# A change to a kernel

A Trainium2 kernel in raw Bass. Each change is traced through the code before it is run; then its result is given, and at the end why.

## The inputs

From the reference program:

~~~python
kernel_name = 'mk_decoder_preln_d2_seqx_r4_8694d9'
~~~

The reference program's inputs, by name, type and shape:

~~~text
x: float32 [8, 256, 256]
ctx_2048: float32 [8, 256, 512]
mask_BxS2_fk1: float32 [8, 256]
mask_BxS2_if0: int32 [8, 256]
L0_attn_Wq: float32 [256, 256]
L0_attn_Wk: float32 [256, 256]
L0_attn_Wv: float32 [256, 256]
L0_attn_Wo: float32 [256, 256]
L0_attn_bo: float32 [256]
L0_xattn_W_src: float32 [512, 512]
L0_xattn_b_src: float32 [512]
L0_xattn_W_tgt: float32 [256, 256]
L0_xattn_b_tgt: float32 [256]
L0_xattn_W_out: float32 [256, 512]
L0_xattn_b_out: float32 [256]
L0_ffn_w_router: float32 [256, 8]
L0_ffn_b_router: float32 [8]
L0_ffn_w1: float32 [8, 256, 1024]
L0_ffn_b1: float32 [8, 1024]
L0_ffn_w2: float32 [8, 1024, 256]
L0_ffn_b2: float32 [8, 256]
L1_attn_Wq: float32 [256, 256]
L1_attn_Wk: float32 [256, 256]
L1_attn_Wv: float32 [256, 256]
L1_attn_Wo: float32 [256, 256]
L1_xattn_W_in: float32 [256, 256]
L1_xattn_b_in: float32 [256]
L1_xattn_g_res: float32 [256]
L1_xattn_g_init: float32 [512]
L1_ffn_gate_w: float32 [8, 256]
L1_ffn_gate_b: float32 [8]
L1_ffn_expert_w: float32 [8, 256, 256]
L1_ffn_expert_b: float32 [8, 256]
~~~

## The kernel

This version passes the check below. Parts that the changes do not touch are left out, as marked.

~~~python
from contextlib import ExitStack
import concourse.bass as bass
from concourse import mybir
F32 = mybir.dt.float32
BF16 = mybir.dt.bfloat16
I32 = mybir.dt.int32
U32 = mybir.dt.uint32
ALU = mybir.AluOpType
ACT = mybir.ActivationFunctionType
X = mybir.AxisListType.X
P = 128
NB = 8
S = 256
TB = S // P
D = 256
# ... lines 16 to 21 left out
F = 1024
FT = F // P
XH, XD = 8, 32
RH, RD = 16, 16
# ... lines 26 to 33 left out
        self.sem, self.per = sem, per
# ... lines 35 to 37 left out
class HalfSignal:
    def __init__(self, sems, per, first=0):
        self.sems, self.per, self.first = sems, per, first
    def __call__(self, b, j=None):
        i, h = b
        return self.sems[h], i * self.per + (self.first + (self.per if j is None else j))
class OwnSignal:
    def __init__(self, sem, per):
        self.sem, self.per = sem, per
# ... lines 47 to 50 left out
        self.sems, self.per = sems, per
# ... lines 52 to 55 left out
        for sem, count in [(s.sem, 2 * s.per)] if isinstance(s, OwnSignal) else [(x, s.per) for x in s.sems]:
# ... lines 57 to 61 left out
def decoder(nc, a):
    with ExitStack() as ctx:
        def sb(name, shape, dt=F32):
            return ctx.enter_context(nc.sbuf_tensor(name, shape, dt))
        def sem(name):
            return ctx.enter_context(nc.semaphore(name))
        g = {}
        bank = [[ctx.enter_context(nc.psum_tensor(f"bank{h}{k}", [P, 512], F32)) for k in range(4)]
                for h in range(2)]
# ... lines 71 to 77 left out
        for name, shape in (("qkv_w", [P, DT, 768]), ("attn_out_w", [P, DT, D]), ("win_w", [P, DT, D]),
                            ("gate_w", [P, DT, NE]), ("rope_cos", [P, TB, 512]), ("rope_sin", [P, TB, 512]),
                            ("b_in", [P, D]), ("gate_b", [P, NE]), ("g_res", [P, DT]),
# ... lines 81 to 83 left out
        for name, per, first in (("sent", 64, 32), ("p_in", 32, 0), ("got_in", 64, 0)):
            g[name] = HalfSignal([sem(f"{name}{h}") for h in range(2)], per, first)
# ... lines 86 to 101 left out
def norm_stats(dve, x, stats, mv, var, got, b, scale_add=(1.0, LN_EPS)):
    h = b[1]
    for t in range(TB):
        dve.bn_stats(stats[h][:, t, :], x(t)).then_inc(got["stats"].sem, 1)
    for t in range(TB):
        dve.wait_ge(*got["stats"](b, t + 1))
        dve.bn_aggr(mv[h][:, t, :], stats[h][:, t, :]).then_inc(got["mv"].sem, 1)
    dve.wait_ge(*got["mv"](b))
    dve.tensor_scalar(var[h][:, :], mv[h][:, :, 1], *scale_add, ALU.mult, ALU.add).then_inc(got["var"].sem, 1)
def norm_apply(dve, x, xn, mv, rstd, got, b):
    h = b[1]
    dve.wait_ge(*got["rstd"](b))
    for t in range(TB):
        dve.tensor_scalar(xn[h][:, t, :], x(t), mv[h][:, t, 0:1], rstd[h][:, t:t + 1],
                          ALU.subtract, ALU.mult).then_inc(got["xn"].sem, 1)
# ... lines 117 to 121 left out
def layer0(nc, a, g, used):
    with ExitStack() as ctx:
# ... lines 124 to 127 left out
        def sem(name):
            used.append(ctx.enter_context(nc.semaphore(name)))
            return used[-1]
        def sig(name, per):
            return Signal(sem(name), per)
        def turns(name, per):
            return HalfSignal([sem(f"{name}{h}") for h in range(2)], per)
# ... lines 135 to 146 left out
        bank, x_all = g["bank"], g["x_all"]
# ... lines 148 to 161 left out
        before = sb("before", [P, P])
# ... lines 163 to 165 left out
        mhalf = sb("mhalf", [P, TB])
# ... lines 167 to 203 left out
        s_const, s_x, s_cast = sem("layer0_constants_loaded"), sem("x_loaded"), sem("constants_cast")
        s_zero, s_set = sem("zeros_set"), sem("memsets_done")
        src_in = HalfSignal([sem(f"src_loaded{h}") for h in range(2)], 48)
# ... lines 207 to 232 left out
        def load(eng, out, src_ap, s, bc=False):
            eng.dma_start(out, src_ap.partition_broadcast(P) if bc else src_ap).then_inc(s, 16)
# ... lines 235 to 245 left out
        layer1_loads = [
# ... lines 247 to 251 left out
            (g["b_in"][:, :], a["L1_xattn_b_in"].partition_broadcast(P)), (g["gate_b"][:, :], a["L1_ffn_gate_b"].partition_broadcast(P)),
# ... lines 253 to 260 left out
        def _(sp):
            def load_src(n, h):
                sp.dma_start(src[h][:, :, :], a["ctxT"][bass.ds(n * DC, DC), :].rearrange("(c p) s -> p c s", p=P)).then_inc(src_in.sems[h], 16)
                sp.dma_start(mask_row[h][:, :], a["mask"][bass.ds(n * S, S)].partition_broadcast(P)).then_inc(src_in.sems[h], 16)
                sp.dma_start(mask_col[h][:, :], a["maskC"][:, bass.ds(n * TB, TB)]).then_inc(src_in.sems[h], 16)
            sp.dma_start(x_all[:, 0:4, :], x_tiles[:, 0:4, :]).then_inc(s_x, 16)
            for out, src_ap in const_loads[:8]:
                sp.dma_start(out, src_ap).then_inc(s_const, 16)
            for h in range(2):
                load_src(h, h)
            with sp.Fori(0, PAIRS - 1) as i:
                for h in range(2):
                    sp.wait_ge(*xq_r((i, h)))
                    sp.wait_ge(*xv_r((i, h)))
                    sp.wait_ge(*mb_r((i, h)))
                    load_src(i * 2 + (h + 2), h)
        @block.gpsimd
        def _(pool):
            pool.memset(zeros[:, :], 0.0).then_inc(s_zero, 1)
            pool.memset(mhalf[:, :], -0.5).then_inc(s_set, 1)
            pool.memset(onesb[:, :], 1.0).then_inc(s_set, 1)
            pool.memset(carry[:, :], 0.0).then_inc(s_set, 1)
            pool.iota(expert_ids[:, :, :], [[0, 4], [1, NE]], base=0, channel_multiplier=0,
                      allow_small_or_imprecise_dtypes=True).then_inc(s_set, 1)
            pool.wait_ge(s_zero, 1)
# ... lines 286 to 288 left out
            pool.wait_ge(s_set, 4)
            pool.wait_ge(s_const, n_const)
            pool.wait_ge(s_x, 64)
            def power(N, b):
                pool.wait_ge(*N["var"](b))
                pool.tensor_tensor(rstd[b[1]][:, :], var[b[1]][:, :], mhalf[:, :], ALU.pow).then_inc(N["rstd"].sem, 1)
            with pool.Fori(0, PAIRS) as i:
                B = [(i, 0), (i, 1)]
                for b in B:
                    power(N1, b)
                for b in B:
                    x = x_all[:, bass.ds(tile_of(b), TB), :]
                    pool.wait_ge(*N1["xn"](b))
                    pool.tensor_tensor(idle[:, 2 * 0 + b[1]:2 * 0 + b[1] + 1], mhalf[:, 0:1], mhalf[:, 0:1], ALU.add).then_inc(idle_r.sem, 1)
                    pool.tensor_tensor(x, x, lin_b[:, :].unsqueeze(1).broadcast_to([P, TB, D]), ALU.add).then_inc(xb1.sem, 1)
                for b in B:
                    power(N2, b)
                for b in B:
# ... lines 307 to 309 left out
                    for t in range(TB):
                        pool.tensor_tensor(xv[h][:, t, :], vb[h][:, t, :], mask_col[h][:, t:t + 1].broadcast_to([P, D]),
                                           ALU.mult).then_inc(xv_r.sem, 1)
                for b in B:
                    x = x_all[:, bass.ds(tile_of(b), TB), :]
                    pool.wait_ge(*N2["xn"](b))
                    pool.tensor_tensor(idle[:, 2 * 1 + b[1]:2 * 1 + b[1] + 1], mhalf[:, 0:1], mhalf[:, 0:1], ALU.add).then_inc(idle_r.sem, 1)
                    pool.tensor_tensor(x, x, out_b[:, :].unsqueeze(1).broadcast_to([P, TB, D]), ALU.add).then_inc(xb2.sem, 1)
                for b in B:
                    power(N3, b)
                for b in B:
                    h = b[1]
                    pool.wait_ge(*slot_r(b))
                    pool.wait_ge(sent.sems[0], sent.first)
                    pool.wait_ge(sent.sems[1], sent.first)
                    pool.tensor_tensor(idle[:, 2 * 2 + b[1]:2 * 2 + b[1] + 1], mhalf[:, 0:1], mhalf[:, 0:1], ALU.add).then_inc(idle_r.sem, 1)
# ... lines 326 to 335 left out
        def _(act):
            for q in range(1, 4):
                act.dma_start(x_all[:, 4 * q:4 * q + 4, :], x_tiles[:, 4 * q:4 * q + 4, :]).then_inc(s_x, 16)
            for out, src_ap in const_loads[8:]:
                act.dma_start(out, src_ap).then_inc(s_const, 16)
            act.wait_ge(s_const, n_const)
            act.activation(identb[:, :], identf[:, :], ACT.Copy).then_inc(s_cast, 1)
            act.activation(beforeb[:, :], before[:, :], ACT.Copy).then_inc(s_cast, 1)
            for out, src_ap in layer1_loads:
                act.dma_start(out, src_ap).then_inc(g["s_l1"], 16)
            def evac(out, psum, waits, done):
                for w in waits:
                    act.wait_ge(*w)
                act.activation(out, psum, ACT.Copy).then_inc(done, 1)
# ... lines 350 to 396 left out
        def _(pe):
            pe.wait_ge(s_const, n_const)
            pe.wait_ge(s_cast, 2)
            pe.wait_ge(s_set, 4)
            with pe.Fori(0, PAIRS) as i:
# ... lines 402 to 506 left out
                def values(b, ch):
# ... lines 508 to 512 left out
                    for j, s in [(j, s) for first in (0, 1) for s in range(TB) for j in (first, first + 2)]:
# ... lines 514 to 561 left out
        def _(dve):
            dve.wait_ge(s_x, 64)
            dve.wait_ge(s_const, n_const)
            dve.wait_ge(s_set, 4)
            with dve.Fori(0, PAIRS) as i:
# ... lines 567 to 602 left out
                for b in B:
# ... lines 604 to 607 left out
                    for t in range(TB):
                        dve.scalar_tensor_tensor(xt(b)(t), bank[h][1][:, t * D:(t + 1) * D], qrec[h][:, t:t + 1], xt(b)(t),
                                                 ALU.mult, ALU.add).then_inc(x1.sem, 1)
# ... lines 611 to 615 left out
                for b in B:
                    h = b[1]
                    dve.wait_ge(*xk_psum(b))
                    for c in range(DT):
                        dve.scalar_tensor_tensor(xk[h][:, c, :], bank[h][0][:, c * S:(c + 1) * S], key_b[:, c:c + 1], mask_row[h][:, :],
                                                 ALU.add, ALU.mult).then_inc(xk_r.sem, 1)
                    dve.wait_ge(*xv_psum(b))
                    dve.tensor_tensor(vb[h][:, :, :], bank[h][3][:, :].rearrange("p (t d) -> p t d", t=TB),
                                      val_b[:, :].unsqueeze(1).broadcast_to([P, TB, D]), ALU.add).then_inc(vb_r.sem, 1)
                for b in B:
                    h = b[1]
                    dve.wait_ge(*xq_psum(b))
                    for c in range(DT):
                        dve.scalar_tensor_tensor(xq[h][:, c, :], bank[h][1][:, c * S:(c + 1) * S], tgt_b[:, c:c + 1], mask_row[h][:, :],
                                                 ALU.add, ALU.mult).then_inc(xq_r.sem, 1)
# ... lines 631 to 657 left out
                for b in B:
# ... lines 659 to 662 left out
                    dve.tensor_tensor(x, bank[h][1][:, :].rearrange("p (t d) -> p t d", t=TB), x, ALU.add).then_inc(x2.sem, TB)
# ... lines 664 to 669 left out
                for b in B:
                    h = b[1]
                    dve.wait_ge(*lg_psum(b))
                    dve.tensor_tensor(logit[h][:, :, :], bank[h][2][:, 0:TB * NE].rearrange("p (t e) -> p t e", t=TB),
                                      router_b[:, :].unsqueeze(1).broadcast_to([P, TB, NE]), ALU.add).then_inc(lg_r.sem, 1)
# ... lines 675 to 689 left out
                    dve.tensor_tensor(ohb[h][:, :, :], oneh[h][:, :, 0, :], oneh[h][:, :, 1, :], ALU.add).then_inc(ohb_r.sem, 1)
                for b in B:
                    h = b[1]
                    dve.wait_ge(*cnt_psum(b))
                    dve.tensor_tensor(taken[h][:, :, :], bank[h][3][:, 0:TB * NE].rearrange("p (t e) -> p t e", t=TB),
                                      carry[:, :].unsqueeze(1).broadcast_to([P, TB, NE]), ALU.add).then_inc(taken_r.sem, 1)
                    dve.wait_ge(*taken_r(b))
                    dve.tensor_tensor(carry[:, :], carry[:, :], bank[h][3][:, 2 * NE:3 * NE], ALU.add).then_inc(carry_r.sem, 1)
                    for t in range(TB):
                        dve.tensor_tensor(posm[h][:, t, :, :], oneh[h][:, t, :, :], taken[h][:, t, :].unsqueeze(1).broadcast_to([P, 2, NE]),
                                          ALU.mult).then_inc(posm_r.sem, 1)
                    dve.wait_ge(*posm_r(b))
                    dve.tensor_reduce(pos[h][:, :, :], posm[h][:, :, :, :], X, ALU.add).then_inc(pos_r.sem, 1)
# ... lines 703 to 708 left out
                    dve.scalar_tensor_tensor(rowf[h][:, :, :], topf[h][:, :, :], float(CAP), posc[h][:, :, :], ALU.mult, ALU.add).then_inc(route_r.sem, 1)
                    dve.wait_ge(*route_r(b, 4))
                    dve.tensor_tensor(slotf[h][:, :, :], rowf[h][:, :, :], over[h][:, :, :], ALU.add).then_inc(route_r.sem, 1)
# ... lines 712 to 718 left out
                    dve.tensor_tensor(wk[h][:, :, :], wk[h][:, :, :], ws[h][:, :].unsqueeze(2).broadcast_to([P, TB, 2]), ALU.mult).then_inc(wgt_r.sem, 1)
                    dve.wait_ge(*wgt_r(b, 3))
                    dve.tensor_reduce(ws[h][:, :], wk[h][:, :, :], X, ALU.add).then_inc(wgt_r.sem, 1)
# ... lines 722 to 726 left out
                    dve.tensor_tensor(g["choice_w"][:, bass.ds(tile_of(b), TB), :], wk[h][:, :, :],
                                      ws[h][:, :].unsqueeze(2).broadcast_to([P, TB, 2]), ALU.mult).then_inc(route_r.sem, 1)
                finish(dve, dve_own)
def experts(nc, a, g, used):
    with ExitStack() as ctx:
# ... lines 732 to 735 left out
        def sem(name):
            used.append(ctx.enter_context(nc.semaphore(name)))
            return used[-1]
        def sig(name, per):
            return Signal(sem(name), per)
        def turns(name, per):
            return HalfSignal([sem(f"{name}{h}") for h in range(2)], per)
        bank, identf = g["bank"], g["identf"]
        w1, w2 = sb2("w1", [P, DT, F]), sb2("w2", [P, FT, D])
        b1, b2 = sb2("b1", [P, FT]), sb2("b2", [P, D])
        rows, rowsT = sb2("rows", [P, len(SLOTS), D]), sb2("rowsT", [P, DT, CAP])
        hid, outr = sb2("hid", [P, FT, CAP]), sb2("outr", [P, len(SLOTS), D])
        decayT, upto = sb("decayT", [P, TB, S]), sb("upto", [P, TB, S])
        uptob, ones = sb("uptob", [P, TB, S], BF16), sb("ones", [P, P])
        place, zero = sb("place", [P, TB]), sb("zero", [P, S])
        g_init, mhalf = sb("g_init", [P, D]), sb("mhalf_m", [P, TB])
        lens = sb2("lens", [P, S], I32)
        patch, square = sb2("patch", [P, TB, DC]), sb2("square", [P, TB, DC])
        lensf, ends, wrap = sb2("lensf", [P, S]), sb2("ends", [P, S]), sb2("wrap", [P, S])
        hit, hits = sb2("hit", [P, TB, S]), sb2("hits", [P, TB])
        edge = sb2("edge", [P, TB, P], BF16)
        plug, pick = sb2("plug", [P, S]), sb2("pick", [P, TB, S])
# ... lines 758 to 764 stand in the diff
        h_psum, h_r = turns("hidden_psum", FT), turns("hidden_r", FT)
        o_psum, o_r = sig("expert_out_psum", 3), sig("expert_out_r", 3)
# ... lines 767 to 784 stand in the diff
                done = out_sent.sems[h]
                sp.dma_start(expert_rows[bass.ds(n * CAP, 2 * P), :].rearrange("(t p) d -> p t d", p=P), outr[h][:, 0:2, :]).then_inc(done, 16)
# ... lines 787 to 798 stand in the diff
            for h in range(2):
                sp.wait_ge(*out_sent((PAIRS - 1, h)))
        @block.gpsimd
        def _(pool):
            pool.memset(mhalf[:, :], -0.5).then_inc(s_set, 1)
            pool.memset(zero[:, :], 0.0).then_inc(s_set, 1)
            pool.memset(ones[:, :], 1.0).then_inc(s_set, 1)
            pool.iota(place[:, :], [[P, TB]], base=0, channel_multiplier=1, allow_small_or_imprecise_dtypes=True).then_inc(s_set, 1)
            def load(n, h):
                pool.dma_start(lens[h][:, :], a["patch_lens"][bass.ds(n * S, S)].partition_broadcast(P)).then_inc(p_in.sems[h], 16)
                pool.dma_start(patch[h][:, :, :], a["ctx"][bass.ds(n * S, S), :].rearrange("(t p) d -> p t d", p=P)).then_inc(p_in.sems[h], 16)
            for h in range(2):
                load(h, h)
            pool.wait_ge(s_set, 4)
            def power(b):
                pool.wait_ge(*ms_r(b))
                pool.tensor_tensor(rrms[b[1]][:, :], msq[b[1]][:, :], mhalf[:, :], ALU.pow).then_inc(rr_r.sem, 1)
            with pool.Fori(0, PAIRS - 1) as i:
                B = [(i, 0), (i, 1)]
                for b in B:
                    power(b)
                for b in B:
# ... lines 821 to 823 left out
                    load(i * 2 + (b[1] + 2), b[1])
            for h in range(2):
                power((PAIRS - 1, h))
        @block.scalar
        def _(act):
            KT = "(c p) n -> p c n"
            act.dma_start(decayT[:, :, :], a["c_decayT"].rearrange(KT, p=P)).then_inc(s_const, 16)
            act.dma_start(upto[:, :, :], a["c_upto"].rearrange(KT, p=P)).then_inc(s_const, 16)
            act.dma_start(g_init[:, :], a["L1_xattn_g_init"][0:D].partition_broadcast(P)).then_inc(s_const, 16)
            act.wait_ge(s_const, n_const)
            act.activation(uptob[:, :, :], upto[:, :, :], ACT.Copy).then_inc(s_cast, 1)
            with act.Fori(0, PAIRS) as i:
# ... lines 836 to 840 left out
                        act.activation(square[h][:, t, :], patch[h][:, t, :], ACT.Square, accum_out=ssum[h][:, t:t + 1]).then_inc(sq_r.sem, 1)
                for j in range(FT):
                    for b in B:
                        h = b[1]
                        act.wait_ge(*h_psum(b, j + 1))
                        act.activation(hid[h][:, j, :], bank[h][j % 4][:, 0:CAP], ACT.Gelu, bias=b1[h][:, j:j + 1]).then_inc(h_r.sems[h], 1)
                for b in B:
                    act.wait_ge(*st_psum(b))
                    act.activation(state[b[1]][:, :, :].rearrange("p t d -> p (t d)"), bank[b[1]][3][:, :], ACT.Copy).then_inc(st_r.sem, 1)
        @block.tensor
        def _(pe):
            pe.wait_ge(s_cast, 1)
            with pe.Fori(0, PAIRS) as i:
# ... lines 854 to 876 stand in the diff
                        for c in range(DT):
                            last = pe.matmul(bank[h][j % 4][:, 0:CAP], w1[h][:, c, j * P:(j + 1) * P], rowsT[h][:, c, :],
                                             start=(c == 0), stop=(c == DT - 1))
                        last.then_inc(h_psum.sems[h], 1)
                for b in B:
                    h = b[1]
                    pe.wait_ge(*u_r(b))
                    pe.wait_ge(*h_r(b))
                    for t in range(TB):
                        for q in range(t + 1):
                            last = pe.matmul(bank[h][3][:, t * D:(t + 1) * D], decayT[:, q, t * P:(t + 1) * P], u[h][:, q, :],
                                             start=(q == 0), stop=(q == t))
                    last.then_inc(st_psum.sem, 1)
# ... lines 890 to 895 stand in the diff
                        last.then_inc(o_psum.sem, 1)
                for b in B:
                    h = b[1]
                    pe.wait_ge(*st_r(b))
                    pe.wait_ge(*pick_r(b))
                    for t in range(TB):
                        for q in range(TB):
# ... lines 903 to 910 stand in the diff
            dve.wait_ge(s_set, 4)
            dve.wait_ge(g["s_l1"], g["n_l1"])
            with dve.Fori(0, PAIRS) as i:
                B = [(i, 0), (i, 1)]
                for b in B:
                    h = b[1]
                    dve.wait_ge(*rt_psum(b))
                    for c in range(DT):
                        dve.tensor_copy(rowsT[h][:, c, :], bank[h][c][:, 0:CAP]).then_inc(rt_r.sem, 1)
                for b in B:
                    h = b[1]
                    dve.wait_ge(*p_in(b))
                    dve.tensor_copy(lensf[h][:, :], lens[h][:, :]).then_inc(ends_r.sem, 1)
                    dve.wait_ge(*ends_r(b, 1))
                    dve.tensor_tensor_scan(ends[h][:, :], lensf[h][:, :], zero[:, :], -1.0, ALU.add, ALU.add).then_inc(ends_r.sem, 1)
# ... lines 926 to 928 left out
                    dve.tensor_tensor(ends[h][:, :], ends[h][:, :], wrap[h][:, :], ALU.add).then_inc(ends_r.sem, 1)
# ... lines 930 to 933 left out
                    dve.tensor_reduce(hits[h][:, :], hit[h][:, :, :], X, ALU.max).then_inc(edge_r.sem, 1)
                    dve.wait_ge(*edge_r(b, 1))
                    for t in range(TB):
                        dve.tensor_scalar(edge[h][:, t, :], ones[:, :], hits[h][:, t:t + 1], None, ALU.mult).then_inc(edge_r.sem, 1)
                for b in B:
                    h = b[1]
                    dve.wait_ge(*sq_r(b))
                    dve.tensor_scalar(msq[h][:, :], ssum[h][:, :], 1.0 / DC, 1e-5, ALU.mult, ALU.add).then_inc(ms_r.sem, 1)
                for b in B:
                    h = b[1]
                    dve.wait_ge(*cs_psum(b))
                    dve.tensor_scalar(plug[h][:, :], bank[h][3][:, 0:S], -1.0, 0.0, ALU.add, ALU.max).then_inc(plug_r.sem, 1)
# ... lines 946 to 949 left out
                    h = b[1]
                    dve.wait_ge(*rr_r(b))
                    for t in range(TB):
                        dve.scalar_tensor_tensor(u[h][:, t, :], patch[h][:, t, 0:D], rrms[h][:, t:t + 1], g_init[:, :],
                                                 ALU.mult, ALU.mult).then_inc(u_r.sem, 1)
                for b in B:
                    h = b[1]
                    dve.wait_ge(*out_sent(b, 0))
                    for t, (s0, n) in enumerate(SLOTS):
                        dve.wait_ge(*o_psum(b, t + 1))
                        dve.tensor_tensor(outr[h][0:n, t, :], bank[h][t][0:n, 0:D], b2[h][0:n, :], ALU.add).then_inc(o_r.sem, 1)
                for b in B:
# ... lines 962 to 968 stand in the diff
            return ctx.enter_context(nc.sbuf_tensor(name, shape, dt))
        def sb2(name, shape, dt=F32):
            return [sb(f"{name}{h}", shape, dt) for h in range(2)]
        def sem(name):
            used.append(ctx.enter_context(nc.semaphore(name)))
            return used[-1]
        def sig(name, per):
            return Signal(sem(name), per)
        def turns(name, per):
            return HalfSignal([sem(f"{name}{h}") for h in range(2)], per)
        dve_own, early_own = [], []
        idle_r, idle_gr = OwnSignal(sem("pool_idle_b"), 1), OwnSignal(sem("pool_idle_gather"), 1)
# ... lines 981 to 993 left out
        bank, x_all, identf, identb = g["bank"], g["x_all"], g["identf"], g["identb"]
# ... lines 995 to 999 left out
        mhalf = sb("mhalf_b", [P, TB])
        rows_i, wts = sb2("rows_i", [P, TB * 2], U32), sb2("wts", [P, TB, 2])
        got = sb2("got", [P, TB * 2, D])
# ... lines 1003 to 1006 left out
        shared = sb2("shared", [P, 2 * (W1 + W0)])
        roped = [shared[h][:, 0:TB * 2 * RH * 32].rearrange("p (t a c) -> p t a c", t=TB, a=2 * RH) for h in range(2)]
        vals = sb2("vals", [P, TB, RH, 32])
        qkT = sb2("qkT", [P, NG, 2, S])
        top1, top2 = sb2("top1", [P, NT, 8]), sb2("top2", [P, NT, 8])
        nmax = sb2("nmax_b", [P, NT])
        rest, keptT = [x[:, 0:W1 + W0] for x in shared], [x[:, W1 + W0:2 * (W1 + W0)] for x in shared]
        exps, kept = sb2("exps", [P, W1 + W0]), sb2("kept", [P, W1 + W0])
        att, attr, attn = sb2("att", [P, TB, RH, RD + 1]), sb2("attr", [P, TB, RH]), xn
        attT = sb2("attT", [P, DT * S])
        outT = [attT[h][:, 0:S] for h in range(2)]
        idle, idle_v = sb("idle", [P, 4]), sb("idle_v", [P, 2 * NG])
        pooled, pooledb = sb2("pooled", [P, DT]), sb2("pooledb", [P, DT, P])
        ones = sb("ones_b", [P, P])
        gl, gtop, ngt = sb2("gl", [P, NE]), sb2("gtop", [P, 8]), sb2("ngt", [P, 1])
        ge, gates, gsum = sb2("ge", [P, NE]), sb2("gates", [P, NE]), sb2("gsum", [P, 1])
        NH = 3
# ... lines 1024 to 1030 stand in the diff
        N4, N5, N6 = norm_signals("n4", early), norm_signals("n5"), norm_signals("n6")
        qk_psum, v_psum, qk_r, v_r = sig("qk_psum", TB), sig("v_psum", 1), sig("qk_r", TB), sig("v_r", TB)
        rope_a, rope_r = own("rope_parts", TB * 3), sig("roped_r", TB)
        qkT_psum, qkT_r = sig("qkT_psum", NG), sig("qkT_r", NG)
        sc_psum = turns("scores_b_psum", NG)
        top1_r, nmax_r = own_turns("top1_r", NG * NT), turns("nmax_b_r", NG)
        rest_r, top2_r = own_turns("rest_r", NG * NT), own_turns("top2_r", NG * NT)
        exp_r = turns("exps_r", NG)
        kept_r = turns("kept_r", NG)
        kT_psum, kT_r = turns("keptT_psum", NG * 3), turns("keptT_r", NG * 3)
        oT_psum, oT_r, av_psum, av_r = turns("outT_psum", NG), turns("outT_r", NG), turns("att_psum", NG), turns("att_r", NG)
        den_r, attn_r = own("att_recip", 1), sig("attn_r", 1)
        aT_psum, aT_r, ao_psum, x4 = sig("attT_psum", 1), sig("attT_r", 1), sig("att_out_psum", 1), own("x4_ready", 1)
# ... lines 1044 to 1047 left out
        f_psum, y_r = sig("final_psum", 1), HalfSignal([sem(f"y_r{h}") for h in range(2)], 1, 1)
        y_out = HalfSignal([sem(f"y_stored{h}") for h in range(2)], 16, 1)
        EXPERTS = [(0, 0), (1, 0), (2, 0)] + [x for e in range(3, NE) for x in ((e - 3, 1), (e, 0))] + [(e, 1) for e in range(NE - 3, NE)]
        block = ctx.enter_context(nc.Block())
        @block.sync
        def _(sp):
            sp.dma_start(causal[:, :], a["c_causal"]).then_inc(s_const, 16)
            for h in range(2):
                sp.sem_inc(y_out.sems[h], y_out.first)
                sp.sem_inc(y_r.sems[h], y_r.first)
            with sp.Fori(0, PAIRS) as i:
                for b in [(i, 0), (i, 1)]:
                    h = b[1]
                    sp.wait_ge(*y_r(b))
                    sp.dma_start(a["out"][bass.ds((i * 2 + h) * S, S), :].rearrange("(t p) d -> p t d", p=P), y[h][:, :, :]).then_inc(y_out.sems[h], 16)
            for h in range(2):
# ... lines 1064 to 1081 stand in the diff
                pool.tensor_tensor(idle[:, h:h + 1], mhalf[:, 0:1], mhalf[:, 0:1], ALU.add).then_inc(idle_gr.sem, 1)
                for k in range(2 * TB):
                    pool.indirect_dma_start(
# ... lines 1085 to 1090 stand in the diff
                    for b in after:
                        gather(b)
                for b in B:
                    power(var, rstd, N5["var"](b), N5["rstd"].sem, b)
                    x = x_all[:, bass.ds(tile_of(b), TB), :]
                    pool.wait_ge(*N5["xn"](b))
                    pool.tensor_tensor(idle[:, 2 + b[1]:3 + b[1]], mhalf[:, 0:1], mhalf[:, 0:1], ALU.add).then_inc(idle_r.sem, 1)
                    pool.tensor_tensor(x, x, g["depool_all"][:, bass.ds(tile_of(b), TB), :], ALU.add).then_inc(xd.sem, 1)
                for b in B:
                    power(var, rstd, N6["var"](b), N6["rstd"].sem, b)
                finish(pool, [idle_r])
                if not last_turn:
# ... lines 1103 to 1110 stand in the diff
            with pool.Fori(0, PAIRS - 1) as i:
                body(i, False)
            body(PAIRS - 1, True)
        @block.scalar
# ... lines 1115 to 1121 stand in the diff
                act.activation(out, psum, ACT.Copy, **kw).then_inc(done, 1)
            def body(i):
                B = [(i, 0), (i, 1)]
                for b in B:
                    h = b[1]
                    act.wait_ge(*N4["xt"](b))
                    for c in range(DT):
                        copy(xnT[h][:, c * S:(c + 1) * S], bank[h][0][:, c * S:(c + 1) * S], N4["xts"].sem)
                for b in B:
                    h = b[1]
                    for t in range(TB):
                        copy(qk[h][:, t, :], bank[h][2 + t][:, :], qk_r.sem, qk_psum(b, t + 1))
                for b in B:
                    h = b[1]
                    act.wait_ge(*v_psum(b))
                    for t in range(TB):
                        copy(vals[h][:, t, :, 0:RD], bank[h][1][:, t * D:(t + 1) * D].rearrange("p (a c) -> p a c", c=RD), v_r.sem)
# ... lines 1139 to 1144 left out
                def heads_out(b, gr):
                    h = b[1]
                    copy(att[h][:, :, gr:RH:NG, :], bank[h][3][:, S:2 * S].rearrange("p (t a c) -> p t a c", t=TB, a=GH)[:, :, :, 0:RD + 1],
                         av_r.sems[h], av_psum(b, gr + 1))
                steps = [(b, gr) for gr in range(NG) for b in B]
                for n_step, (b, gr) in enumerate(steps):
# ... lines 1151 to 1154 left out
                    for k, (o, n) in enumerate(SPAN):
# ... lines 1156 to 1158 left out
                        last = act.activation(exps[h][:, o:o + n], src, ACT.Exp, bias=nmax[h][:, k:k + 1], scale=RD ** -0.5)
# ... lines 1160 to 1184 left out
                    if e == 0:
                        act.wait_ge(*ngt_r(b))
                        act.activation(ge[h][:, :], gl[h][:, :], ACT.Exp, bias=ngt[h][:, 0:1]).then_inc(ge_r.sem, 1)
                    act.wait_ge(*e_psum(b, e + 1))
                    if e >= NH:
                        act.wait_ge(*acc_r(b, e - NH + 1))
                    for o in range(DT):
                        last = act.activation(hid[h][e % NH][:, o * S:(o + 1) * S], bank[h][e % 3][:, o * S:(o + 1) * S], ACT.Gelu,
                                              bias=g["expert_b"][:, e, o:o + 1])
                    last.then_inc(e_r.sems[h], 1)
            with act.Fori(0, PAIRS - 1) as i:
                body(i)
            body(PAIRS - 1)
# ... lines 1198 to 1204 stand in the diff
            def body(i, last_turn):
                B, after = [(i, 0), (i, 1)], [(i + 1, 0), (i + 1, 1)]
                def scores(b, gr):
                    h = b[1]
                    r0 = 32 * gr
                    if gr == 0:
                        pe.wait_ge(*qkT_r(b))
                    else:
                        pe.wait_ge(*kT_r(b, 3 * gr))
                    for k, (o, n) in enumerate(SPAN):
                        q, t = k % GH, 1 if k < GH else 0
                        out = bank[h][o // 512][:, o % 512:o % 512 + n]
                        pe.matmul(out, qkT[h][r0:r0 + RD, q, 0, t * P:(t + 1) * P], qkT[h][r0:r0 + RD, q, 1, 0:n], start=True, stop=False)
# ... lines 1218 to 1247 left out
                def weighted(b, gr):
# ... lines 1249 to 1252 left out
                    for s in range(TB):
                        for j in range(GH):
                            last = pe.matmul(bank[h][3][32 * j:32 * j + 32, s * P:S], vals[h][:, s, j * NG + gr, :],
# ... lines 1256 to 1343 left out
                        turn_rows(after[0])
                    expert(B[h], e)
                    if e == 0:
                        gate_logits(B[h])
                turn_back(B[0])
                if not last_turn:
                    pe.wait_ge(*e_r(B[1]))
                    turn_rows(after[1])
                turn_back(B[1])
            for h in range(2):
                turn_rows((0, h))
            with pe.Fori(0, PAIRS - 1) as i:
                body(i, False)
# ... lines 1357 to 1363 stand in the diff
                h = b[1]
                dve.tensor_copy(rows_i[h][:, :].rearrange("p (t k) -> p t k", k=2), g["choice_row"][:, bass.ds(tile_of(b), TB), :]).then_inc(idx_r.sem, 1)
                dve.tensor_copy(wts[h][:, :, :], g["choice_w"][:, bass.ds(tile_of(b), TB), :]).then_inc(wts_r.sem, 1)
            def combine(b):
                h = b[1]
                dve.wait_ge(*wts_r(b))
                dve.wait_ge(*got_in(b))
                for k in range(2):
                    for t in range(TB):
                        if k:
                            dve.wait_ge(*comb(b, t + 1))
                        dve.scalar_tensor_tensor(xt(b)(t), got[h][:, 2 * t + k, :], wts[h][:, t, k:k + 1], xt(b)(t),
                                                 ALU.mult, ALU.add).then_inc(comb.sem, 1)
# ... lines 1377 to 1379 left out
            def body(i, last_turn):
                B, after = [(i, 0), (i, 1)], [(i + 1, 0), (i + 1, 1)]
                for b in B:
                    h = b[1]
                    for t in range(TB):
# ... lines 1385 to 1387 left out
                        heads = roped[h][:, t, :, 0:RD]
# ... lines 1389 to 1391 left out
                        dve.tensor_tensor(heads, qk[h][:, t, :].rearrange("p (a c) -> p a c", c=RD),
                                          g["rope_cos"][:, t, :].rearrange("p (a c) -> p a c", c=RD), ALU.mult).then_inc(rope_a.sem, 1)
                        dve.wait_ge(*rope_a(b, 3 * t + 3))
                        dve.tensor_tensor(heads, heads, turned[h][:, t, :].rearrange("p (a c) -> p a c", c=RD), ALU.add).then_inc(rope_r.sem, 1)
# ... lines 1396 to 1398 left out
                for gr in range(NG):
                    for b in B:
# ... lines 1401 to 1406 left out
                        dve.tensor_scalar(nmax[h][:, :], top1[h][:, :, 0], -RD ** -0.5, None, ALU.mult).then_inc(nmax_r.sems[h], 1)
# ... lines 1408 to 1418 left out
                def attention_rows(b):
                    h = b[1]
                    dve.wait_ge(*av_r(b))
                    dve.reciprocal(attr[h][:, :, :], att[h][:, :, :, RD]).then_inc(den_r.sem, 1)
                    dve.wait_ge(*den_r(b))
                    dve.tensor_tensor(attn[h][:, :, :].rearrange("p t (a c) -> p t a c", c=RD), att[h][:, :, :, 0:RD],
                                      attr[h][:, :, :].unsqueeze(3).broadcast_to([P, TB, RH, RD]), ALU.mult).then_inc(attn_r.sem, 1)
                def after_attention(b):
# ... lines 1427 to 1429 left out
                    dve.tensor_tensor(x, bank[h][1][:, :].rearrange("p (t d) -> p t d", t=TB), x, ALU.add).then_inc(x4.sem, 1)
                    dve.wait_ge(*x4(b))
                    norm_stats(dve, xt(b), stats, mv, var, N5, b, (1.0 + RMS_EPS, RMS_EPS * LN_EPS))
                def after_patches(b):
# ... lines 1434 to 1437 left out
                    dve.tensor_tensor(x, bank[h][1][:, :].rearrange("p (t d) -> p t d", t=TB), x, ALU.add).then_inc(x5.sem, 1)
                    dve.wait_ge(*x5(b))
                    norm_stats(dve, xt(b), stats, mv, var, N6, b)
                def pooled_rows(b):
                    h = b[1]
                    dve.wait_ge(*N6["xts"](b))
                    for c in range(DT):
                        dve.tensor_scalar(pooledb[h][:, c, :], ones[:, :], pooled[h][:, c:c + 1], 1.0 / S, ALU.mult, ALU.mult).then_inc(pb_r.sem, 1)
                def gate(b):
                    h = b[1]
                    dve.wait_ge(*gl_psum(b))
                    dve.tensor_tensor(gl[h][:, :], bank[h][3][:, 0:NE], g["gate_b"][:, :], ALU.add).then_inc(gl_r.sem, 1)
# ... lines 1450 to 1456 left out
                    dve.tensor_reduce(gsum[h][:, :], gates[h][:, :], X, ALU.add).then_inc(gm_r.sem, 1)
# ... lines 1458 to 1461 left out
                def output(b):
# ... lines 1463 to 1465 left out
                    dve.tensor_tensor(y[h][:, :, :], bank[h][3][:, :].rearrange("p (t d) -> p t d", t=TB), x_all[:, bass.ds(tile_of(b), TB), :],
                                      ALU.add).then_inc(y_r.sems[h], 1)
# ... lines 1468 to 1480 left out
                for n, (e, h) in enumerate(EXPERTS):
# ... lines 1482 to 1488 left out
                    else:
                        dve.wait_ge(*acc_r(b, e))
                        dve.scalar_tensor_tensor(acc[h][:, :], hid[h][e % NH][:, :], gates[h][:, e:e + 1], acc[h][:, :], ALU.mult, ALU.add).then_inc(acc_r.sems[h], 1)
                    if not last_turn:
                        if n in (4, 6):
                            combine(after[n // 2 - 2])
                        if n in (8, 9):
                            first_stats(after[n - 8])
                        if n in (10, 11):
                            norm_apply(dve, xt(after[n - 10]), xn, mv, rstd, N4, after[n - 10])
                for b in B:
                    output(b)
                finish(dve, dve_own)
                if not last_turn:
                    finish(dve, early_own)
            for h in range(2):
# ... lines 1505 to 1510 stand in the diff
                norm_apply(dve, xt((0, h)), xn, mv, rstd, N4, (0, h))
            finish(dve, early_own)
            with dve.Fori(0, PAIRS - 1) as i:
                body(i, False)
            body(PAIRS - 1, True)
def constants():
    import numpy as np
    n = np.arange(1, RD // 2 + 1, dtype=np.float64)
    t = 10.0 + 6.0 * n
    for _ in range(60):
        f = t / (2 * np.pi) * np.log(t / (2 * np.pi * np.e)) - (n - 0.875)
        t = t - f / (np.log(t / (2 * np.pi)) / (2 * np.pi))
# ... lines 1523 to 1527 left out
    K = RD // 2
# ... lines 1529 to 1537 left out
    c_cos = np.concatenate([np.tile(qc.reshape(S, RD), (1, RH)), np.tile(kc.reshape(S, RD), (1, RH))], 1).astype(np.float32)
    c_sin = np.concatenate([np.tile(qs.reshape(S, RD), (1, RH)), np.tile(ks.reshape(S, RD), (1, RH))], 1).astype(np.float32)
    logp = np.float32(-0.001)
    dt = -np.log(-np.expm1(logp))
    decay, first = float(np.exp(-dt)), float(np.exp(logp))
    i, j = np.arange(S)[:, None], np.arange(S)[None, :]
    gap = np.where(j >= i, j - i, 0)
    c_decayT = np.where(j >= i, first * decay ** gap, 0.0)
# ... lines 1546 to 1554 left out
def kernel(**inputs):
# ... lines 1556 to 1560 left out
    arrays = {
# ... lines 1562 to 1569 left out
        "L0_ffn_b1C": v["L0_ffn_b1"].reshape(NE, FT, P).transpose(0, 2, 1).reshape(NE * P, FT),
# ... lines 1571 to 1591 left out
~~~

## The check

Each version is built for the chip and then run in the instruction-level simulator with its race detector on. The run must end, and the outputs must be finite and agree with the reference within bounds. A version can fail by a data race, a semaphore race, a deadlock, NaN or inf, wrong values, a read of memory that it has not written, or a refusal by the build. The simulator fills memory that was never written with NaN and refuses most reads of bytes that still belong to an earlier tile.

## Change 1, to the kernel above

~~~diff
--- before.py
+++ after.py
@@ -758,7 +758,8 @@
         ssum, msq, rrms = sb2("ssum", [P, TB]), sb2("msq", [P, TB]), sb2("rrms", [P, TB])
         u, state = sb2("u", [P, TB, D]), sb2("state", [P, TB, D])
         s_const, s_set, s_cast = sem("experts_constants_loaded"), sem("m_memsets_done"), sem("m_cast")
-        w_in = HalfSignal([sem(f"expert_loaded{h}") for h in range(2)], 96)
+        w1_in = HalfSignal([sem(f"rows_and_w1_loaded{h}") for h in range(2)], 64)
+        w2_in = HalfSignal([sem(f"w2_loaded{h}") for h in range(2)], 32)
         p_in = g["p_in"]
         out_sent = HalfSignal([sem(f"expert_rows_stored{h}") for h in range(2)], 32, 1)
         rt_psum, rt_r = sig("rowsT_psum", 1), sig("rowsT_r", DT)
@@ -767,18 +768,22 @@
         sq_r, ms_r, rr_r, u_r = sig("square_r", TB), sig("msq_r", 1), sig("rrms_r", 1), sig("u_r", TB)
         ends_r, hit_r, edge_r = sig("ends_r", 4), sig("hit_r", TB), sig("edge_r", TB + 1)
         cs_psum, plug_r, pick_r = sig("edge_count_psum", 1), sig("plug_r", 1), sig("pick_r", TB)
-        st_psum, st_r, dp_psum, dp_r = sig("state_psum", 1), sig("state_r", 1), sig("depool_psum", 1), sig("depool_r", 1)
+        st_psum, st_r, dp_psum = sig("state_psum", 1), sig("state_r", 1), sig("depool_psum", 1)
+        dp_done = HalfSignal([sem(f"depool_r{h}") for h in range(2)], 1, 1)
         n_const = 16 * 3
+        EDGE_J = 5
         block = ctx.enter_context(nc.Block())
         slots, expert_rows = g["slots"], g["expert_rows"]
         @block.sync
         def _(sp):
-            def load(n, h):
-                got = w_in.sems[h]
+            def load_first(n, h):
+                got = w1_in.sems[h]
                 sp.dma_start(rows[h][:, 0:2, :], slots[bass.ds(n * CAP, 2 * P), :].rearrange("(t p) d -> p t d", p=P)).then_inc(got, 16)
                 sp.dma_start(rows[h][0:CAP - 2 * P, 2, :], slots[bass.ds(n * CAP + 2 * P, CAP - 2 * P), :]).then_inc(got, 16)
                 sp.dma_start(w1[h][:, :, :], a["L0_ffn_w1"][bass.ds(n * D, D), :].rearrange("(c p) f -> p c f", p=P)).then_inc(got, 16)
                 sp.dma_start(b1[h][:, :], a["L0_ffn_b1C"][bass.ds(n * P, P), :]).then_inc(got, 16)
+            def load_second(n, h):
+                got = w2_in.sems[h]
                 sp.dma_start(b2[h][:, :], a["L0_ffn_b2"][bass.ds(n * D, D)].partition_broadcast(P)).then_inc(got, 16)
                 sp.dma_start(w2[h][:, :, :], a["L0_ffn_w2"][bass.ds(n * F, F), :].rearrange("(c p) d -> p c d", p=P)).then_inc(got, 16)
             def store(n, h):
@@ -787,12 +792,18 @@
                 sp.dma_start(expert_rows[bass.ds(n * CAP + 2 * P, CAP - 2 * P), :], outr[h][0:CAP - 2 * P, 2, :]).then_inc(done, 16)
             for h in range(2):
                 sp.sem_inc(out_sent.sems[h], out_sent.first)
-                load(h, h)
+                sp.sem_inc(dp_done.sems[h], dp_done.first)
+                load_first(h, h)
+            for h in range(2):
+                load_second(h, h)
             with sp.Fori(0, PAIRS - 1) as i:
+                for h in range(2):
+                    sp.wait_ge(*h_r((i, h)))
+                    load_first(i * 2 + (h + 2), h)
                 for h in range(2):
                     sp.wait_ge(*o_r((i, h)))
                     store(i * 2 + h, h)
-                    load(i * 2 + (h + 2), h)
+                    load_second(i * 2 + (h + 2), h)
             for h in range(2):
                 sp.wait_ge(*o_r((PAIRS - 1, h)))
                 store(NE - 2 + h, h)
@@ -854,23 +865,27 @@
                 B = [(i, 0), (i, 1)]
                 for b in B:
                     h = b[1]
-                    pe.wait_ge(*w_in(b))
+                    pe.wait_ge(*w1_in(b))
                     for c in range(DT):
                         for t, (s0, n) in enumerate(SLOTS):
                             last = pe.transpose(bank[h][c][:, s0:s0 + n], rows[h][0:n, t, c * P:(c + 1) * P], identf[0:n, 0:n])
                     last.then_inc(rt_psum.sem, 1)
-                for b in B:
-                    h = b[1]
-                    pe.wait_ge(*edge_r(b))
-                    for t in range(TB):
-                        last = pe.matmul(bank[h][3][:, 0:S], edge[h][:, t, :], uptob[:, t, :], start=(t == 0), stop=(t == TB - 1))
-                    last.then_inc(cs_psum.sem, 1)
                 for j in range(FT):
+                    if j == EDGE_J:
+                        for b in B:
+                            h = b[1]
+                            pe.wait_ge(*edge_r(b))
+                            pe.wait_ge(*h_r(b, 4))
+                            for t in range(TB):
+                                last = pe.matmul(bank[h][3][:, 0:S], edge[h][:, t, :], uptob[:, t, :], start=(t == 0), stop=(t == TB - 1))
+                            last.then_inc(cs_psum.sem, 1)
                     for b in B:
                         h = b[1]
                         if j == 0:
                             pe.wait_ge(*rt_r(b))
                         if j == 3:
+                            pe.wait_ge(*dp_done(b, 0))
+                        if j == FT - 1:
                             pe.wait_ge(*plug_r(b))
                         if j >= 4:
                             pe.wait_ge(*h_r(b, j - 3))
@@ -890,6 +905,8 @@
                 for b in B:
                     h = b[1]
                     for t, (s0, n) in enumerate(SLOTS):
+                        if t == 0:
+                            pe.wait_ge(*w2_in(b))
                         for j in range(FT):
                             last = pe.matmul(bank[h][t][0:n, 0:D], hid[h][:, j, s0:s0 + n], w2[h][:, j, :],
                                              start=(j == 0), stop=(j == FT - 1))
@@ -903,8 +920,6 @@
                             last = pe.matmul(bank[h][3][:, t * D:(t + 1) * D], pick[h][:, q, t * P:(t + 1) * P], state[h][:, q, :],
                                              start=(q == 0), stop=(q == TB - 1))
                     last.then_inc(dp_psum.sem, 1)
-                for b in B:
-                    pe.wait_ge(*dp_r(b))
         @block.vector
         def _(dve):
             dve.wait_ge(s_const, n_const)
@@ -962,7 +977,7 @@
                     h = b[1]
                     dve.wait_ge(*dp_psum(b))
                     dve.tensor_tensor(g["depool_all"][:, bass.ds(tile_of(b), TB), :], bank[h][3][:, :].rearrange("p (t d) -> p t d", t=TB),
-                                      g["b_in"][:, :].unsqueeze(1).broadcast_to([P, TB, D]), ALU.add).then_inc(dp_r.sem, 1)
+                                      g["b_in"][:, :].unsqueeze(1).broadcast_to([P, TB, D]), ALU.add).then_inc(dp_done.sems[h], 1)
 def layer1(nc, a, g, used):
     with ExitStack() as ctx:
         def sb(name, shape, dt=F32):
@@ -1024,7 +1039,7 @@
         hid = [[sb(f"hid_b{h}{k}", [P, 512])[:, :] for k in range(NH - 1)] + [turned[h][:, 1, :]] for h in range(2)]
         acc, y = [turned[h][:, 0, :] for h in range(2)], sb2("y", [P, TB, D])
         idle_vr = own("dve_idle", NG)
-        s_zero, s_set, s_const, s_cast = sem("pads_zeroed"), sem("b_memsets_done"), sem("causal_loaded"), sem("causal_cast")
+        s_half, s_zero, s_set, s_const, s_cast = sem("minus_half_set"), sem("pads_zeroed"), sem("b_memsets_done"), sem("causal_loaded"), sem("causal_cast")
         idx_r, wts_r = sig("rows_i_r", 1), early("wts_r", 1)
         got_in = g["got_in"]
         comb = early("combined", 2 * TB)
@@ -1064,18 +1079,8 @@
                 sp.wait_ge(*y_out((PAIRS - 1, h)))
         @block.gpsimd
         def _(pool):
-            pool.memset(mhalf[:, :], -0.5).then_inc(s_set, 1)
-            pool.memset(ones[:, :], 1.0).then_inc(s_set, 1)
-            for h in range(2):
-                pool.memset(shared[h][:, :], 0.0).then_inc(s_set, 1)
-                pool.memset(vals[h][:, :, :, RD:32], 0.0).then_inc(s_zero, 1)
-            pool.wait_ge(s_zero, 2)
-            for h in range(2):
-                pool.memset(vals[h][:, :, :, RD], 1.0).then_inc(s_set, 1)
-            pool.wait_ge(s_set, 6)
-            def power(v, out, waits, done, b):
-                pool.wait_ge(*waits)
-                pool.tensor_tensor(out[b[1]][:, :], v[b[1]][:, :], mhalf[:, :], ALU.pow).then_inc(done, 1)
+            pool.memset(mhalf[:, :], -0.5).then_inc(s_half, 1)
+            pool.wait_ge(s_half, 1)
             def gather(b):
                 h = b[1]
                 pool.wait_ge(*idx_r(b))
@@ -1085,6 +1090,19 @@
                         out=got[h][:, k, :], out_offset=None, in_=g["expert_rows"],
                         in_offset=bass.IndirectOffsetOnAxis(ap=rows_i[h][:, k:k + 1], axis=0),
                         bounds_check=NE * CAP - 1, oob_is_err=False).then_inc(got_in.sems[h], 16)
+            for h in range(2):
+                gather((0, h))
+            pool.memset(ones[:, :], 1.0).then_inc(s_set, 1)
+            for h in range(2):
+                pool.memset(shared[h][:, :], 0.0).then_inc(s_set, 1)
+                pool.memset(vals[h][:, :, :, RD:32], 0.0).then_inc(s_zero, 1)
+            pool.wait_ge(s_zero, 2)
+            for h in range(2):
+                pool.memset(vals[h][:, :, :, RD], 1.0).then_inc(s_set, 1)
+            pool.wait_ge(s_set, 5)
+            def power(v, out, waits, done, b):
+                pool.wait_ge(*waits)
+                pool.tensor_tensor(out[b[1]][:, :], v[b[1]][:, :], mhalf[:, :], ALU.pow).then_inc(done, 1)
             def body(i, last_turn):
                 B, after = [(i, 0), (i, 1)], [(i + 1, 0), (i + 1, 1)]
                 if not last_turn:
@@ -1103,8 +1121,6 @@
                     for b in after:
                         power(var, rstd, N4["var"](b), N4["rstd"].sem, b)
                     finish(pool, [idle_gr])
-            for h in range(2):
-                gather((0, h))
             for h in range(2):
                 power(var, rstd, N4["var"]((0, h)), N4["rstd"].sem, (0, h))
             finish(pool, [idle_gr])
@@ -1115,7 +1131,7 @@
         def _(act):
             act.wait_ge(s_const, 16)
             act.activation(causalb[:, :], causal[:, :], ACT.Copy).then_inc(s_cast, 1)
-            act.wait_ge(s_set, 6)
+            act.wait_ge(s_set, 5)
             def copy(out, psum, done, *waits, **kw):
                 for w in waits:
                     act.wait_ge(*w)
@@ -1198,7 +1214,7 @@
         @block.tensor
         def _(pe):
             pe.wait_ge(s_cast, 1)
-            pe.wait_ge(s_set, 6)
+            pe.wait_ge(s_set, 5)
             def turn_rows(b):
                 pe.wait_ge(*N4["xn"](b))
                 transpose_rows(pe, bank[b[1]][0], xn[b[1]], identf).then_inc(N4["xt"].sem, 1)
@@ -1357,7 +1373,6 @@
             body(PAIRS - 1, True)
         @block.vector
         def _(dve):
-            dve.wait_ge(s_set, 6)
             def xt(b):
                 return lambda t: x_all[:, bass.ds(tile_of(b) + t, 1), :].rearrange("p a d -> p (a d)")
             def choices(b):
@@ -1505,6 +1520,7 @@
                 choices((0, h))
             for h in range(2):
                 combine((0, h))
+            dve.wait_ge(s_set, 5)
             for h in range(2):
                 first_stats((0, h))
             for h in range(2):
~~~

### Trace

1. The diff, hunk by hunk.
- Experts semaphores: `w_in` (96) becomes `w1_in` (64) and `w2_in` (32).
- `dp_r` becomes the half signal `dp_done`, per 1, first 1. `EDGE_J = 5` is added.
- Sync: `load` is split. `load_first` carries rows, w1, b1; `load_second` carries b2, w2. In the loop `load_first` follows `h_r`, and store plus `load_second` follow `o_r`.
- Tensor: transposes wait for `w1_in`. The edge matmuls into `bank[h][3]` move to j = 5. j = 3 waits for `dp_done(b, 0)`, j = 7 for `plug_r`. The output matmuls wait for `w2_in`. The closing `pe.wait_ge(*dp_r(b))` goes.
- Vector: the depool add increments `dp_done.sems[h]`.
- Layer 1: new `s_half`; the first gathers move ahead of the memsets; the `s_set` target goes from 6 to 5; the vector wait moves below `combine`.

2. Counts of the split loads. `load_first` issues rows twice, w1 and b1: 4 x 16 = 64. `load_second` issues b2 and w2: 32. `w1_in(b)` asks i*64 + 64: 64 at i = 0, 128 at i = 1, PAIRS*64 on the last trip. The prologue plus PAIRS - 1 loop loads give exactly that. The next load on a half is issued only after `h_r` of the trip before, which depends on that trip's `w1_in` having been met, so two fills never share the count.

3. Can `load_first` overwrite data in use? It waits for `h_r((i, h))`, all 8 Gelus of the half. Those follow every hidden matmul, the last readers of `w1[h]`, and the Gelus are the readers of `b1[h]`. The rows were read by the transposes, which precede those matmuls. `load_second` waits for all three `o_r`, after the w2 matmuls and the b2 adds. Both are safe.

4. `dp_done`. Sync adds 1 per half before the loop. The wait at j = 3 asks i + 1. At i = 0 that is 1, which only the sync increment can give, since the vector increment needs `dp_psum` from later on the same tensor queue. At i = 1 it asks 2, so both must have arrived. On the last trip it asks PAIRS. Hence the bank 3 write at j = 3 follows the depool read of the trip before.

5. Bank 3 within a trip. j = 3 writes it and ACT reads it; `h_r(b, 4)` covers j = 0..3. At j = 5 the edge matmuls write columns 0:S, the vector engine reads them for `plug`, and j = 7 waits for `plug_r` before writing. Its read is covered by the full `h_r(b)` ahead of the state matmuls, and ACT's copy by `st_r` ahead of the pick matmuls. Bank 1 at j = 5 is guarded by `h_r(b, 2)`. All ordered.

6. Could the move to j = 5 close a cycle? `edge_r` needs rowsT copies, lens and the edge work, none needing a hidden matmul past j = 4. ACT serves j = 0..3 without anything from the edge. `plug_r` needs `cs_psum`, issued at j = 5, before the wait at j = 7. The mean-square wait needs `sq_r`, which ACT makes ahead of its Gelu loop. No cycle.

7. The removed block: which orderings went with `pe.wait_ge(*dp_r(b))`? It held the tensor engine at the end of a trip until the vector engine had done its depool adds. On that FIFO queue these stand after
`dve.tensor_tensor(outr[h][0:n, t, :], bank[h][t][0:n, 0:D], b2[h][0:n, :], ALU.add).then_inc(o_r.sem, 1)`.
So it also protected banks 0, 1 and 2, not just bank 3. `dp_done` at j = 3 comes later than the transposes.

8. First tensor writes of trip i + 1: `pe.transpose(bank[h][c][:, s0:s0 + n], ...)` with c = 0, 1, after `pe.wait_ge(*w1_in(b))` alone. Does that wait imply the `outr` reads of trip i? The new sync loop issues `load_first(i * 2 + (h + 2), h)` after `sp.wait_ge(*h_r((i, h)))`. It stands ahead of `sp.wait_ge(*o_r((i, h)))` in the same body. Formerly the load followed `o_r`, so even that route was closed; now it is open. `h_r` is met before the output matmuls even start.

9. Other waits on the tensor queue between the output matmuls of trip i and those transposes: `st_r` and `pick_r`. `st_r` is ACT's copy of the state. `pick_r` belongs to the vector stage after `plug`; its lines 946 to 949 are left out, but they lie before the `u` stage and so before `outr`. Neither can stand for an `outr` read.

10. Concretely, i = 0 to 1, half 0. The tensor engine writes `bank[0][0]` for t = 0 and increments `o_psum`. The vector engine may still be held by `out_sent(b, 0)` or `rr_r`, and then reads `bank[0][0]`. The tensor engine goes on through t = 1, 2, half 1, and the pick matmuls, meets `w1_in` = 128 (slots, w1 and b1 for expert 2), and transposes into `bank[0][0]`. No semaphore runs from the `outr` add to this transpose. The same holds for `bank[0][1]`, `bank[1][0]` and `bank[1][1]`. The Trainium skill's PSUM page says that a tensor write and a vector read on one bank and quadrant at once is a collision, with no hardware arbitration; ordering needs a semaphore.

11. Is bank 2 also exposed? j = 2 comes after `rt_r(b)` of trip i + 1 at j = 0, whose copies follow the `outr` adds on the vector queue. Bank 2 is covered, as is bank 0 from j = 0 on. Only the transposes are bare.

12. Layer 1. `s_set` gets ones 1, shared 2, `vals` column `RD` 2: 5, matching every printed wait. `mhalf` is behind `s_half` before the first gather's idle op. `choices` feeds `idx_r` without waiting for `s_set`, so the gathers proceed and the memsets follow; the vector wait for 5 stands after `combine`. No deadlock, and the `ones` and `shared` writes still precede the stats and body.

13. Weighing. Loads, counts, bank 3 and layer 1 hold up. The fault is the unordered pair in banks 0 and 1 across trips: the vector `outr` read against the next trip's transpose. Values might come out right when the vector engine is quick, but the missing order exists on every schedule and a race detector should report it. The forecast is a data race on PSUM in the experts block.

Verdict before the run: it fails with a data race (chance of passing: 6 in 100).

### Result

The version failed with a data race.

~~~text
PsumBankConflict: PSUM bank conflict (core 0): PE WRITE(bank00) and the earlier DVE READ(bank00) both use PSUM bank 0, partitions 0-31, and nothing orders them: the earlier instruction is DVE instruction #883 and engine PE is only synchronized with DVE instructions through #882.
Prior Instruction I-1988 : DVE TensorTensor wait:S[expert_out_psum]>=R[DVE_tmp_1931] out=[dt.float32@outr0_set:[[768, 128], [1, 256]]] in=[dt.float32@bank00_set:[[512, 128], [1, 256]], dt.float32@b20_set:[[256, 128], [1, 256]]] op=AluOpType.add  update:S[expert_out_r]++1
Current Instruction I-1699 :  PE Matmult wait:S[rows_and_w1_loaded0]>=R[PE_tmp_1696] out=[dt.float32@bank00_set:[[512, 128], [1, 128]]] in=[dt.float32@identf_set:[[128, 128], [1, 128]], dt.float32@rows0_set:[[768, 128], [1, 128]]] start_tensor_calc=True stop_tensor_calc=True is_transpose=True tile_size=(128, 128) tile_position=(0, 0) 
~~~

## Trying a fix

Steps 8 and 10 found it: I-1699 is the transpose into bank00 behind `rows_and_w1_loaded0`; I-1988, DVE #883, is the `outr` add reading it; PE is synchronized through #882. A trip-end wait on `o_r` supplies the order and keeps `load_first` early.

~~~diff
--- before.py
+++ after.py
@@ -921,4 +921,6 @@
                                              start=(q == 0), stop=(q == TB - 1))
                     last.then_inc(dp_psum.sem, 1)
+                for b in B:
+                    pe.wait_ge(*o_r(b))
         @block.vector
         def _(dve):
~~~

`o_r(b)` counts all three `outr` adds of a half, so every transpose of the next trip follows the reads of banks 0 and 1 in both halves. Bank 3 keeps `dp_done`. No new cycle is visible: the adds need output matmuls already issued, and the removed `dp_r` wait stood later on the same vector queue. The sync engine already uses this count. The remaining risk is a second fault hidden behind the first, likely only in left-out lines. Chance of passing: 90 in 100.

The patched version passed the check.

The run confirms that the pair reported in bank00 is gone and that no fault behind it shows; the patched version was not run on a chip. The patch cures the fault for both halves. It orders slightly more than needed: the bank 2 add was already covered through `rt_r`, and half 0's transposes now also wait for half 1's adds, which gives up that overlap. The early `load_first` stays. One phrase before the run is inexact: the removed `dp_r` wait stood on the tensor queue, and it is the depool adds that it counted that stand later on the vector queue than the `outr` adds.

## Why change 1 failed

Before the change two orderings protected the transposes. The removed `pe.wait_ge(*dp_r(b))` followed the depool adds, which stand after all `outr` adds on the vector queue, and the old `load` followed `sp.wait_ge(*o_r((i, h)))`.

The rule is in the Trainium skill's PSUM page: accesses by two engines to one bank and quadrant need a semaphore. On a chip the results could be wrong if the accesses overlap, or if the transpose overwrites an unread result (not run).

The trace in hindsight. The forecast of a data race was right, for the right cause. Step 8 decided it; step 7 had named the removed wait's side effect.

Step 10 has one false detail: "may still be held by `out_sent(b, 0)` or `rr_r`". Before any output matmul the tensor engine waits for `u_r` of both halves, and each `u` product follows `rr_r`, so `rr_r` cannot be the hold. At i = 0, the trip that the step names, `out_sent(b, 0)` asks only 1, which the sync engine gives ahead of that half's first load, so it is no lasting hold there either. The race needs no hold, only the missing order.

The counts recompute: 64 and 32 per load group, `dp_done` i + 1, `s_set` 5. Step 9 leaned on left-out lines for `pick_r`. The failing run names bank00; banks 01, 10 and 11 share the pattern and are not named. The patched version orders all four.

To carry over. When a load is split to start earlier and an end-of-loop wait is dropped, list every PSUM bank and SBUF buffer that the old load wait and the dropped wait protected indirectly, and find a remaining order by semaphores for each before the next trip's first write to it.
